# A change to a kernel

A Trainium2 kernel in Tile for eight cores. Each change is traced through the code before it is run; then its result is given, and at the end why.

## The reference

~~~python
import numpy as np
import jax
import jax.numpy as jnp
def _softmax(x, axis=-1):
    return jax.nn.softmax(x, axis=axis)
def _gelu(x):
    return jax.nn.gelu(x, approximate=True)
def _silu(x):
    return jax.nn.silu(x)
def _sigmoid(x):
    return jax.nn.sigmoid(x)
def _layernorm(x, axis=-1, eps=1e-05):
    m = jnp.mean(x, axis=axis, keepdims=True)
    v = jnp.var(x, axis=axis, keepdims=True)
    return (x - m) / jnp.sqrt(v + eps)
def _scatter_add(tgt, idx, src, axis=0):
    return tgt.at[idx].add(src)
def _segment_sum(src, seg, n):
    return jax.ops.segment_sum(src, seg, n)
kernel_name = 'mk_cond_resid_d2_seqx_r2_7f5997'
def setup_float32(seed: int=0):
    np.random.seed(seed)
    _w = jnp.asarray
    def _rec_inputs():
        import jax
        import jax.numpy as jnp
        _rk = jax.random.key(0)
        x = -0.000125 + 0.9999 * jax.random.normal(jax.random.fold_in(_rk, 1), (8, 512, 512), jnp.float32)
        _lenS = 512 - jax.random.randint(jax.random.fold_in(_rk, 7), (8,), 0, max(1, 512 // 4) + 1, jnp.int32)
        _lenS2 = 512 - jax.random.randint(jax.random.fold_in(_rk, 8), (8,), 0, max(1, 512 // 4) + 1, jnp.int32)
        cond_1024 = 0.00513981 + 1.0024 * jax.random.normal(jax.random.fold_in(_rk, 11), (8, 512), jnp.float32)
        return (x, cond_1024)
    x, cond_1024 = _rec_inputs()
    def _L0_cond_setup():
        import jax, jax.numpy as jnp
        import numpy as np
        IN_FEATURES = 512
        OUT_FEATURES = 512
        BATCH = 32
        SEQ = 512
        EPS = 1e-08
        key = jax.random.key(0)
        k1, k2, k3 = jax.random.split(key, 3)
        Efou = jax.random.normal(k1, (BATCH, SEQ, IN_FEATURES), dtype=jnp.float32)
        y = jax.random.normal(k2, (BATCH, IN_FEATURES), dtype=jnp.float32)
        weight = jax.random.normal(k3, (IN_FEATURES, OUT_FEATURES), dtype=jnp.float32)
        return {'Efou': Efou, 'y': y, 'weight': weight}
    _L0_cond_all = _L0_cond_setup()
    _L0_cond_in = {k: v for k, v in _L0_cond_all.items() if k in ('weight',)}
    del _L0_cond_all
    def _L1_cond_setup():
        import jax, jax.numpy as jnp
        import numpy as np
        EPS = 1e-08
        key = jax.random.key(0)
        ks = jax.random.split(key, 8)
        B, S, D, H = (8, 1024, 512, 512)
        scale = 1.0 / np.sqrt(D)
        return {'input_seq': jax.random.normal(ks[0], (B, S, D), dtype=jnp.float32), 'initial_hidden': jax.random.normal(ks[1], (B, H), dtype=jnp.float32), 'W_f': jax.random.normal(ks[2], (H, D), dtype=jnp.float32) * scale, 'b_f': jnp.zeros((H,), dtype=jnp.float32), 'W_i': jax.random.normal(ks[3], (H, D), dtype=jnp.float32) * scale, 'b_i': jnp.zeros((H,), dtype=jnp.float32), 'W_h': jax.random.normal(ks[4], (H, D), dtype=jnp.float32) * scale, 'b_h': jnp.zeros((H,), dtype=jnp.float32)}
    _L1_cond_all = _L1_cond_setup()
    _L1_cond_in = {k: v for k, v in _L1_cond_all.items() if k in ('W_f', 'b_f', 'W_i', 'b_i', 'W_h', 'b_h')}
    del _L1_cond_all
    return {'x': x, 'cond_1024': cond_1024, 'L0_cond_weight': _L0_cond_in['weight'], 'L1_cond_W_f': _L1_cond_in['W_f'], 'L1_cond_b_f': _L1_cond_in['b_f'], 'L1_cond_W_i': _L1_cond_in['W_i'], 'L1_cond_b_i': _L1_cond_in['b_i'], 'L1_cond_W_h': _L1_cond_in['W_h'], 'L1_cond_b_h': _L1_cond_in['b_h']}
def reference_float32(x, cond_1024, L0_cond_weight, L1_cond_W_f, L1_cond_b_f, L1_cond_W_i, L1_cond_b_i, L1_cond_W_h, L1_cond_b_h):
    import jax
    import jax.numpy as jnp
    def _L0_cond_ref(Efou, y, weight):
        import jax, jax.numpy as jnp
        import numpy as np
        IN_FEATURES = 512
        OUT_FEATURES = 512
        BATCH = 32
        SEQ = 512
        EPS = 1e-08
        scale = 1.0 / np.sqrt(np.float32(weight.shape[0]))
        ys = y * scale
        d = jax.lax.rsqrt(jnp.einsum('bi,io->bo', ys * ys, weight * weight) + EPS)
        out = jnp.einsum('bsi,io->bso', Efou * ys[:, None, :], weight) * d[:, None, :]
        return out
    def _L1_cond_ref(input_seq, initial_hidden, W_f, b_f, W_i, b_i, W_h, b_h):
        import jax, jax.numpy as jnp
        import numpy as np
        EPS = 1e-08
        forget_gate = jax.nn.sigmoid(jnp.einsum('bsd,hd->bsh', input_seq, W_f) + b_f)
        input_gate = jax.nn.sigmoid(jnp.einsum('bsd,hd->bsh', input_seq, W_i) + b_i)
        gate_sum = forget_gate + input_gate + EPS
        forget_norm = forget_gate / gate_sum
        input_norm = input_gate / gate_sum
        candidate = jnp.einsum('bsd,hd->bsh', input_seq, W_h) + b_h
        new_info = input_norm * candidate
        log_ret = jnp.log(forget_norm + EPS)
        log_cumprod = jnp.cumsum(log_ret, axis=1)
        B, _, H = log_cumprod.shape
        padded = jnp.concatenate([jnp.zeros((B, 1, H), dtype=log_cumprod.dtype), log_cumprod], axis=1)
        scaling = jnp.exp(log_cumprod[:, -1:, :] - padded[:, :-1, :])
        hidden = jnp.cumsum(scaling * new_info, axis=1)
        hidden = hidden + jnp.exp(log_cumprod) * initial_hidden[:, None, :]
        return hidden
    x = x + _L0_cond_ref(x, cond_1024, L0_cond_weight)
    x = x + _L1_cond_ref(x, cond_1024, L1_cond_W_f, L1_cond_b_f, L1_cond_W_i, L1_cond_b_i, L1_cond_W_h, L1_cond_b_h)
    return x
_drawn_inputs = setup_float32
def setup_float32(seed=0):
    import zlib
    import numpy as np
    out = dict(_drawn_inputs(seed))
    spreads = {'L1_cond_b_f': (0.0, 0.8), 'L1_cond_b_i': (0.0, 0.8), 'L1_cond_b_h': (0.0, 0.8)}
    factors = {'L1_cond_W_f': 6.228, 'L1_cond_W_i': 7.557, 'L1_cond_W_h': 4.47}
    for name, (base, spread) in spreads.items():
        noise = np.random.default_rng([zlib.crc32(name.encode()), seed]).standard_normal(out[name].shape)
        drawn = base * np.exp(spread * noise) if base else spread * noise
        out[name] = jnp.asarray(drawn.astype(out[name].dtype))
    for name, factor in factors.items():
        out[name] = (out[name] * factor).astype(out[name].dtype)
    return out
def setup_inputs():
    return {k: jnp.asarray(v).astype(jnp.bfloat16) for k, v in setup_float32(0).items()}
def reference(**inputs):
    out = reference_float32(**{k: v.astype(jnp.float32) for k, v in inputs.items()})
    return jax.tree.map(lambda v: v.astype(jnp.bfloat16), out)
~~~

## The kernel

This version passes the check below.

~~~python
import math
from concourse import mybir
import concourse.bass as bass
from concourse.libnrt import (
    PhysicalAddress,
    get_dma_mask_from_physical,
    logical_to_physical_core_id,
)
ACT = mybir.ActivationFunctionType
OP = mybir.AluOpType
ET = mybir.EngineType
BF = mybir.dt.bfloat16
F32 = mybir.dt.float32
F16 = mybir.dt.float16
GATES = ("L1_cond_W_f", "L1_cond_W_i", "L1_cond_W_h")
EPS = 1e-8
BIG = 1e23
SCALE = 2.0**-63
P = 128
S = 512
D = 512
HC = 256
NH = D // HC
CORES = 8
DIE = 4
NT = D // P
INV = (2, 3)
FIRST = range(8)
ORDER = (0, 2, 1, 3)
def input_shard_spec():
    b = ("core_a", "core_b", "hbm")
    gate = (("core_a", "core_b"), "hbm")
    return {"x": (b, None, None), "cond_1024": (b, None), **{w: gate for w in GATES}}
def _target(arm):
    base = arm.logical - arm.logical % CORES
    return [
        logical_to_physical_core_id(base + r, arm.node_id_4, trn_type="TRN2")
        for r in range(CORES)
    ]
def _sem(n, rank):
    return 11 + FIRST.index(n) if n in FIRST and rank >= DIE else 3 + n
def _engines(arm, phys, ranks):
    return sum(bin(get_dma_mask_from_physical(phys[r], phys[0])).count("1") for r in ranks)
def kernel(tc, ins, outs):
    nc = tc.nc
    out = outs[0]
    x, cond, W = ins["x"], ins["cond_1024"], ins["L0_cond_weight"]
    gate_w = [ins[w] for w in GATES]
    gate_b = [ins["L1_cond_b_f"], ins["L1_cond_b_i"], ins["L1_cond_b_h"]]
    V, A, G, T = nc.vector, nc.scalar, nc.gpsimd, nc.tensor
    with (
        tc.sbuf_pool(name="sb", bufs=1) as sb,
        tc.tile_pool(name="ps", bufs=1, space=bass.MemoryType.PSUM) as ps,
    ):
        def t(name, shape, dt=BF):
            return sb.tile(shape, dt, name=name)
        def bank(tag, bufs):
            def make(name, shape=(P, 512), dt=F32):
                return ps.tile(list(shape), dt, name=name, tag=tag, bufs=bufs)
            return make
        atile, gtile = bank("a", 4), bank("g", 4)
        crow = t("crow", [NT, P])
        cbn = t("cbn", [P, 3 * NT])
        gn = t("gn", [P, 3, 2 * P])
        xn = t("xn", [P, 4, D])
        wn = t("wn", [P, 4, D])
        xv = x[0].rearrange("(c p) i -> p c i", p=P)
        wv = W.rearrange("(k p) o -> p k o", p=P)
        nc.sync.dma_start(out=xn[:, 0:2], in_=xv[:, 0:2])
        nc.sync.dma_start(out=crow[:], in_=cond.rearrange("u (k q) -> (u k) q", q=P))
        nc.sync.dma_start(out=xn[:, 2:4], in_=xv[:, 2:4])
        nc.sync.dma_start(out=wn[:, 0:1], in_=wv[:, 0:1])
        for g in range(3):
            nc.sync.dma_start(out=gn[:, g], in_=gate_w[g][:, :])
        for ks in (slice(1, 2), slice(2, 4)):
            nc.sync.dma_start(out=wn[:, ks], in_=wv[:, ks])
        for g in range(3):
            nc.sync.dma_start(out=cbn[:, g * NT : (g + 1) * NT], in_=gate_b[g].rearrange("(k q) -> q k", q=P))
        ident = t("ident", [P, P])
        ones = t("ones", [P, 512])
        epsc = t("epsc", [P, 1], F32)
        h0 = t("h0", [P, NT], F32)
        cb = t("cb", [P, 3 * NT], F32)
        nb = t("nb", [P, 3 * NT], F32)
        ys = t("ys", [P, NT], F32)
        mine = [t(f"mine{g}", [P, 2 * P]) for g in range(3)]
        every = [t(f"every{g}", [P, CORES, 2 * P]) for g in range(3)]
        xT = t("xT", [P, 4, S])
        ws = t("ws", [P, 4, D])
        wsq = t("wsq", [P, 4, D])
        dl = t("dl", [P, NT], F32)
        tot = t("tot", [P, 3], F32)
        dd = t("dd", [P, NT], F32)
        x1T = t("x1T", [P, 4, S])
        x1m = t("x1m", [P, 2, S])
        dh0 = t("dh0", [P, NT, P])
        pieces = [(hh, st) for hh in range(NH) for st in range(4)]
        big = [t(f"big{n}", [P, CORES, HC]) for n in range(len(pieces))]
        res = [t(f"res{n}", [P, HC]) for n in range(len(pieces))]
        rT = [t(f"rT{st}", [P, D]) for st in range(4)]
        tri = [t(f"tri{hh}", [P, P]) for hh in range(NH)]
        low = t("low", [P, P])
        pre = [t(f"pre{hh}", [P, 2, S + 1], F32) for hh in range(NH)]
        ep = [t(f"ep{hh}", [P, 2, S]) for hh in range(NH)]
        H = [
            dict(
                ab=t(f"ab{n}", [P, 2, S], BF if n in INV else F32),
                q=t(f"q{n}", [P, S]),
                u=t(f"u{n}", [P, S]),
                w=t(f"w{n}", [P, S], F32),
                sF=t(f"sF{n}", [P, 2, S], F32),
                lgF=t(f"lgF{n}", [P, 2, S], F32),
                pre=pre[n // 2][:, n % 2],
                ar=t(f"ar{n}", [P, S], F32),
                ic=t(f"ic{n}", [P, S]),
                cc=t(f"cc{n}", [P, S]),
                er=t(f"er{n}", [P, S]),
                ep=ep[n // 2][:, n % 2],
                rn=t(f"rn{n}", [P, S]),
            )
            for n in range(NT)
        ]
        with (
            tc.collective(
                replica_groups=[list(range(CORES))],
                shared_outs=[b[:] for b in every + big],
                sems=3 + len(pieces) + len(FIRST) + 1,
            ) as cc,
            tc.manual_schedule(engines={ET.PE, ET.Activation, ET.DVE, ET.Pool}),
        ):
            A.preload_act_table_set("natural_log_exp_and_others")
            G.memset(ident[:], 0.0)
            G.affine_select(out=ident[:], in_=ident[:], compare_op=OP.not_equal, fill=1.0, base=0, pattern=[[-1, P]], channel_multiplier=1)
            V.memset(ones[:], 1.0)
            V.memset(epsc[:], EPS)
            for n in range(NT):
                V.memset(H[n]["pre"][:, 0:1], 0.0)
            V.memset(low[:], SCALE)
            all_k = [ones, low]
            for hh in range(NH):
                G.affine_select(out=tri[hh][:], in_=all_k[hh][:, 0:P], compare_op=OP.is_ge, fill=0.0, base=0, pattern=[[1, P]], channel_multiplier=-1)
            warm = atile("warm")
            def warmup(n):
                for _ in range(n):
                    T.matmul(warm[:], ones[:, 0:P], ones[:], start=True, stop=True)
            xp = [gtile(f"xp{k}", (P, 512), BF) for k in range(4)]
            def x_half(k, cs):
                for c in cs:
                    T.transpose(xp[k][:, c * P : (c + 1) * P], xn[:, c, k * P : (k + 1) * P], ident[:])
            mp = []
            def g_turn(g, make):
                mp.append(make(f"mp{g}", (P, 2 * P), BF))
                for k in range(2):
                    T.transpose(mp[g][:, k * P : (k + 1) * P], gn[:, g, k * P : (k + 1) * P], ident[:])
            def share(g, eng):
                eng(mine[g][:], mp[g][:])
                cc.remote_dma_broadcast_einops(every[g][:], mine[g][:], remote_sem=cc.sems[g], repeat="R p f -> S p R f")
            def scaled(k):
                V.tensor_scalar(ws[:, k], wn[:, k], ys[:, k : k + 1], None, OP.mult)
            warmup(4)
            for k in range(4):
                x_half(k, (0, 1))
            ccp = atile("ccp", (P, NT), BF)
            T.transpose(ccp[:], crow[:], ident[0:NT, 0:NT])
            V.tensor_scalar(ys[:], ccp[:], 1.0 / math.sqrt(D), None, OP.mult)
            V.tensor_copy(h0[:], ccp[:])
            x_half(0, (2, 3))
            V.tensor_copy(xT[:, 0, :], xp[0][:])
            x_half(1, (2, 3))
            g_turn(0, atile)
            share(0, V.tensor_copy)
            for k in (2, 3):
                x_half(k, (2, 3))
            A.activation(ws[:, 0], wn[:, 0], ACT.Identity, scale=ys[:, 0:1])
            V.tensor_copy(xT[:, 1, :], xp[1][:])
            A.copy(xT[:, 2, :], xp[2][:])
            scaled(1)
            A.activation(wsq[:, 1], wn[:, 1], ACT.Square, scale=ys[:, 1:2])
            G.tensor_tensor(wsq[:, 0], ws[:, 0], ws[:, 0], OP.mult)
            x1p = [atile(f"x1p{o}") for o in range(4)]
            def mix(k, o):
                T.matmul(x1p[o][:], ws[:, k, o * P : (o + 1) * P], xT[:, k, :], start=(k == 0), stop=(k == 3))
            for o in range(4):
                mix(0, o)
            g_turn(1, gtile)
            share(1, A.copy)
            A.copy(xT[:, 3, :], xp[3][:])
            for o in range(4):
                mix(1, o)
            for k in (2, 3):
                scaled(k)
            for k in (2, 3):
                V.tensor_tensor(wsq[:, k], ws[:, k], ws[:, k], OP.mult)
            mix(2, 0)
            vps = gtile("vps")
            for q in range(4):
                for v in range(4):
                    T.matmul(vps[:, v : v + 1], wsq[:, q, v * P : (v + 1) * P], ones[:, 0:1], start=(q == 0 and v == 0), stop=(q == 3 and v == 3))
            mix(3, 0)
            for o in (1, 2, 3):
                mix(2, o)
                mix(3, o)
            A.activation(dl[:], vps[:, 0:NT], ACT.Ln, bias=epsc[:])
            A.activation(dd[:], dl[:], ACT.Exp, scale=-0.5)
            for o in (1, 3):
                A.activation(x1m[:, o // 2], x1p[o][:], ACT.Identity, scale=dd[:, o : o + 1])
            for o in (0, 2):
                V.scalar_tensor_tensor(x1T[:, o], x1p[o][:], dd[:, o : o + 1], xT[:, o], OP.mult, OP.add)
            V.tensor_tensor(x1T[:, 1], x1m[:, 0], xT[:, 1], OP.add)
            def gate(p, g, n, ks):
                for k in ks:
                    w = every[g][:, 2 * n + k // 2, (k % 2) * P : (k % 2 + 1) * P]
                    T.matmul(p[:], w, x1T[:, k], start=(k == ORDER[0]), stop=(k == ORDER[-1]))
            def bias(g, n):
                return cb[:, g * NT + n : g * NT + n + 1]
            def sigmoid(p, g, n):
                A.activation(H[n]["ab"][:, g], p[:], ACT.Sigmoid, bias=bias(g, n))
            def sums(n):
                h = H[n]
                V.scalar_tensor_tensor(h["sF"][:, 0], h["ab"][:, 0], EPS, h["ab"][:, 1], OP.add, OP.add)
                V.scalar_tensor_tensor(h["sF"][:, 1], h["sF"][:, 0], EPS, h["ab"][:, 0], OP.mult, OP.add)
            def exps(p, g, n):
                A.activation(H[n]["ab"][:, g], p[:], ACT.Exp, scale=-1.0, bias=nb[:, g * NT + n : g * NT + n + 1])
            def invert(n):
                ab = H[n]["ab"][:]
                V.tensor_scalar(ab, ab, BIG, 1.0, OP.min, OP.add)
            def widen(n):
                V.tensor_scalar(H[n]["u"][:], H[n]["ab"][:, 1], EPS, 1.0, OP.mult, OP.add)
            def product(n):
                V.tensor_tensor(H[n]["q"][:], H[n]["ab"][:, 0], H[n]["u"][:], OP.mult)
            def scale_b(n):
                G.tensor_scalar(H[n]["w"][:], H[n]["ab"][:, 1], 1.0 / EPS, 0.0, OP.mult, OP.add)
            def sum_b(n):
                H[n]["s"] = gtile(f"s{n}")
                T.matmul(H[n]["s"][:], ident[:], H[n]["ab"][:, 1], start=True, stop=False)
            def sum_q(n):
                T.matmul(H[n]["s"][:], ident[:], H[n]["q"][:], start=False, stop=True)
            def sum_F(n):
                G.tensor_tensor(H[n]["sF"][:, 1], H[n]["q"][:], H[n]["w"][:], OP.add)
            def log_s(n):
                A.activation(H[n]["lgF"][:, 0], H[n]["s"][:], ACT.Ln, scale=SCALE, accum_out=tot[:, 0:1] if n == 3 else None)
            def log_F(n):
                A.activation(H[n]["lgF"][:, 1], H[n]["sF"][:, 1], ACT.Ln, scale=EPS * SCALE, accum_out=tot[:, 1:2] if n == 3 else None)
            def logs(n):
                h = H[n]
                A.activation(h["lgF"][:], h["sF"][:], ACT.Ln)
            def prefix(n, lo=0, hi=S):
                h = H[n]
                first = h["pre"][:, lo : lo + 1] if lo else 0.0
                V.tensor_tensor_scan(h["pre"][:, 1 + lo : 1 + hi], h["lgF"][:, 1, lo:hi], h["lgF"][:, 0, lo:hi], first, OP.add, OP.subtract)
            def cand(n):
                h = H[n]
                cp = atile(f"cp{n}")
                gate(cp, 2, n, ORDER)
                return cp
            def cand_dve(n, cp, lo=0, hi=S):
                h = H[n]
                V.scalar_tensor_tensor(h["ic"][:, lo:hi], cp[:, lo:hi], bias(2, n), h["ab"][:, 0 if n in INV else 1, lo:hi], OP.add, OP.mult)
            def cand_act(n, cp, lo=0, hi=S):
                A.activation(H[n]["cc"][:, lo:hi], cp[:, lo:hi], ACT.Identity, bias=bias(2, n))
            def cand_pool(n, lo=0, hi=S):
                h = H[n]
                G.tensor_tensor(h["ic"][:, lo:hi], h["cc"][:, lo:hi], h["ab"][:, 0, lo:hi], OP.mult)
            def argument(n, eng, lo=0, hi=S):
                h = H[n]
                eng.tensor_tensor(h["ar"][:, lo:hi], h["pre"][:, lo:hi], h["lgF"][:, 0, lo:hi], OP.add)
            def decay(n, lo=0, hi=S):
                h = H[n]
                A.activation(h["er"][:, lo:hi], h["ar"][:, lo:hi], ACT.Exp, scale=-1.0, bias=tot[:, 2:3] if n == 3 else h["pre"][:, S : S + 1])
            def weigh(n, lo=0, hi=S):
                h = H[n]
                V.tensor_tensor(h["rn"][:, lo:hi], h["ic"][:, lo:hi], h["er"][:, lo:hi], OP.mult)
            def carry(hh, lo=0, hi=S):
                A.activation(ep[hh][:, :, lo:hi], pre[hh][:, :, 1 + lo : 1 + hi], ACT.Exp)
            ops = {}
            def base(hh, st):
                op = ops[hh, st] = gtile(f"op{hh}{st}", (P, HC))
                for ht in range(2):
                    T.matmul(op[:, ht * P : (ht + 1) * P], x1T[:, 2 * hh + ht, st * P : (st + 1) * P], ident[:], start=(ht == 0), stop=False)
            def carried(hh, st, stop=False):
                op = ops[hh, st]
                for ht in range(2):
                    n = 2 * hh + ht
                    T.matmul(op[:, ht * P : (ht + 1) * P], H[n]["ep"][:, st * P : (st + 1) * P], dh0[:, n], start=False, stop=(stop and ht == 1))
            def head(hh, st):
                base(hh, st)
                carried(hh, st)
            def tail(hh, st, *ks):
                for k in ks or range(st + 1):
                    T.matmul(ops[hh, st][:], (tri[hh] if k == st else all_k[hh])[:, 0:P], rT[k][:, hh * HC : (hh + 1) * HC], start=False, stop=(k == st))
            def place(n):
                hh, st = pieces[n]
                return out[:, st * P : (st + 1) * P, hh * HC : (hh + 1) * HC].rearrange("b p o -> p b o")
            def send(n):
                for arm in tc.SwitchCoreId([ET.Pool], n=512):
                    if arm.logical % CORES == 0:
                        if n == 1:
                            nc.gpsimd.dma_start(out=place(n)[:, 0], in_=res[n][:])
                        continue
                    phys = _target(arm)
                    to = PhysicalAddress.from_phys(phys[0], node_id=arm.node_id_4)
                    rank = arm.logical % CORES
                    cc.remote_dma(
                        big[n][:, rank],
                        res[n][:],
                        remote_sem=cc.sems[_sem(n, rank)],
                        local_sem=cc.sems[-1],
                        pid=to.pnc,
                        routing_id=to.rid,
                        dma_engine_mask=get_dma_mask_from_physical(int(arm) % 128, phys[0]),
                    )
                    if n == len(pieces) - 1:
                        cc.wait_inc(
                            cc.sems[-1],
                            len(pieces) * _engines(arm, phys, [rank]),
                            acquire_for_writing=[r[:] for r in res],
                            block_collective=True,
                        )
            rt = {}
            def banks(hh, *groups):
                for sts in groups:
                    bank = atile(f"rt{hh}{sts[0]}", (P, len(sts), HC), BF)
                    for j, st in enumerate(sts):
                        rt[hh, st] = bank[:, j]
            def turn(hh, *sts):
                for ht in range(2):
                    for st in sts:
                        T.transpose(rt[hh, st][:, ht * P : (ht + 1) * P], H[2 * hh + ht]["rn"][:, st * P : (st + 1) * P], ident[:])
            def turned(hh, st, evac):
                evac(rT[st][:, hh * HC : (hh + 1) * HC], rt[hh, st])
            def piece(hh, st, eng):
                n = 4 * hh + st
                eng(res[n][:], ops[hh, st][:])
                send(n)
            def gates(n, fn):
                gp = [gtile(f"gp{n}{g}") for g in range(2)]
                for g in range(2):
                    gate(gp[g], g, n, ORDER)
                    if fn:
                        fn(gp[g], g, n)
                return gp
            gp = [gtile(f"gp0{g}") for g in range(2)]
            for g in range(2):
                cc.wait_inc(cc.sems[g], 16, acquire=[every[g][:]])
                gate(gp[g], g, 0, ORDER[:1])
            g_turn(2, gtile)
            share(2, V.tensor_copy)
            cc.wait_inc(cc.sems[2], 16, acquire=[every[2][:]])
            V.tensor_tensor(x1T[:, 3], x1m[:, 1], xT[:, 3], OP.add)
            for k in ORDER[1:]:
                for g in range(2):
                    gate(gp[g], g, 0, [k])
            V.tensor_copy(cb[:], cbn[:])
            V.tensor_scalar(nb[:], cbn[:], -1.0, None, OP.mult)
            for n in range(NT):
                V.tensor_scalar(dh0[:, n], ident[:], h0[:, n : n + 1], None, OP.mult)
            A.preload_act_table_set("sigmoid_and_others")
            kept = []
            def keep_warm(n):
                kept.append(gtile(f"keep{len(kept)}"))
                for _ in range(n):
                    T.matmul(kept[-1][:], ones[:, 0:P], ones[:], start=True, stop=True)
            for g in range(2):
                sigmoid(gp[g], g, 0)
            sums(0)
            gates(1, sigmoid)
            sums(1)
            A.preload_act_table_set("natural_log_exp_and_others")
            cps = [cand(0)]
            cand_dve(0, cps[0])
            gp = {n: gates(n, None) for n in INV}
            cps += [cand(n) for n in (1, 2)]
            logs(0)
            logs(1)
            prefix(0)
            argument(0, G)
            prefix(1)
            argument(1, G, 0, P)
            argument(1, G, P, S)
            for n in INV:
                for g in range(2):
                    exps(gp[n][g], g, n)
            one, two, three, four, rest = (0, P), (P, 2 * P), (2 * P, 3 * P), (3 * P, S), (2 * P, S)
            copy = V.tensor_copy
            invert(2)
            scale_b(2)
            widen(2)
            product(2)
            sum_F(2)
            sum_b(2)
            decay(0)
            decay(1, *one)
            cand_dve(1, cps[1])
            for n in range(2):
                weigh(n, *one)
            carry(0, *one)
            banks(0, (0, 1), (2, 3))
            turn(0, 0)
            head(0, 0)
            sum_q(2)
            decay(1, P, S)
            carry(0, P, 3 * P)
            invert(3)
            scale_b(3)
            turned(0, 0, copy)
            tail(0, 0)
            sum_b(3)
            widen(3)
            for n in range(2):
                weigh(n, P, S)
            piece(0, 0, A.copy)
            product(3)
            sum_F(3)
            turn(0, 1, 2, 3)
            for st in (1, 2, 3):
                turned(0, st, copy)
            head(0, 1)
            tail(0, 1)
            sum_q(3)
            log_s(2)
            log_F(2)
            piece(0, 1, A.copy)
            log_s(3)
            prefix(2)
            head(0, 2)
            tail(0, 2)
            cps.append(cand(3))
            base(0, 3)
            tail(0, 3, 0, 1, 2)
            log_F(3)
            argument(2, G, *one)
            piece(0, 2, A.copy)
            carry(0, *four)
            carried(0, 3)
            tail(0, 3, 3)
            G.tensor_tensor(tot[:, 2:3], tot[:, 1:2], tot[:, 0:1], OP.subtract)
            for part in (two, three, four):
                argument(2, G, *part)
            prefix(3, *one)
            argument(3, V, *one)
            for n in (3, 2):
                cand_dve(n, cps[n], *one)
            for n in INV:
                decay(n, *one)
            for n in (3, 2):
                weigh(n, *one)
            piece(0, 3, A.copy)
            carry(1, *one)
            prefix(3, *two)
            argument(3, G, *two)
            banks(1, (0,))
            keep_warm(1)
            turn(1, 0)
            head(1, 0)
            turned(1, 0, copy)
            tail(1, 0)
            cand_act(2, cps[2], P, S)
            cand_pool(2, *two)
            cand_dve(3, cps[3], *two)
            prefix(3, *three)
            argument(3, G, *three)
            for n in INV:
                decay(n, *two)
                weigh(n, *two)
            prefix(3, *four)
            piece(1, 0, A.copy)
            carry(1, *two)
            cand_pool(2, *three)
            cand_pool(2, *four)
            keep_warm(1)
            banks(1, (1,), (2,), (3,))
            turn(1, 1)
            head(1, 1)
            tail(1, 1, 0)
            turned(1, 1, copy)
            cand_dve(3, cps[3], *three)
            tail(1, 1, 1)
            for n in INV:
                decay(n, *three)
            piece(1, 1, A.copy)
            for n in INV:
                weigh(n, *three)
            argument(3, V, *four)
            cand_dve(3, cps[3], *four)
            base(1, 2)
            tail(1, 2, 0, 1)
            turn(1, 2)
            base(1, 3)
            tail(1, 3, 0, 1)
            carry(1, *three)
            turned(1, 2, copy)
            carried(1, 2)
            tail(1, 2, 2)
            tail(1, 3, 2)
            for n in INV:
                decay(n, *four)
                weigh(n, *four)
            piece(1, 2, A.copy)
            carry(1, *four)
            turn(1, 3)
            carried(1, 3)
            turned(1, 3, copy)
            tail(1, 3, 3)
            piece(1, 3, A.copy)
            for arm in tc.SwitchCoreId([ET.Pool, ET.SP], n=512):
                if arm.logical % CORES:
                    continue
                phys = _target(arm)
                for n in range(len(pieces)):
                    view = place(n)
                    if n != 1:
                        nc.sync.dma_start(out=view[:, 0], in_=res[n][:])
                    for ranks in (range(1, DIE), range(DIE, CORES)) if n in FIRST else (range(1, CORES),):
                        lo, hi = ranks[0], ranks[-1] + 1
                        cc.wait_inc(cc.sems[_sem(n, lo)], _engines(arm, phys, ranks), acquire=[big[n][:, lo:hi]])
                        nc.sync.dma_start(out=view[:, lo:hi], in_=big[n][:, lo:hi])
~~~

## The check

Each version is built for the chip and then run in the instruction-level simulator with its race detector on. The run must end, and the outputs must be finite and agree with the reference within bounds. A version can fail by a data race, a semaphore race, a deadlock, NaN or inf, wrong values, a read of memory that it has not written, or a refusal by the build. The simulator fills memory that was never written with NaN and refuses most reads of bytes that still belong to an earlier tile. Tile gives a tile its slot at its first write; tiles of one tag take their slots in the order in which the code first writes them, while other ready work may be reordered; a deadlock over slots is found when the kernel is built.

## Change 1, to the kernel above

~~~diff
--- before.py
+++ after.py
@@ -14,8 +14,10 @@
 F16 = mybir.dt.float16
 GATES = ("L1_cond_W_f", "L1_cond_W_i", "L1_cond_W_h")
 EPS = 1e-8
-BIG = 1e23
-SCALE = 2.0**-63
+SHIFT = 101
+UNIT = 2.0**-SHIFT
+BIG = 1e23 * UNIT
+SCALE = 2.0**38
 P = 128
 S = 512
 D = 512
@@ -24,7 +26,7 @@
 CORES = 8
 DIE = 4
 NT = D // P
-INV = (2, 3)
+ON_PE = (2, 3)
 FIRST = range(8)
 ORDER = (0, 2, 1, 3)
 def input_shard_spec():
@@ -98,13 +100,13 @@
         big = [t(f"big{n}", [P, CORES, HC]) for n in range(len(pieces))]
         res = [t(f"res{n}", [P, HC]) for n in range(len(pieces))]
         rT = [t(f"rT{st}", [P, D]) for st in range(4)]
-        tri = [t(f"tri{hh}", [P, P]) for hh in range(NH)]
+        tri = t("tri", [P, P])
         low = t("low", [P, P])
         pre = [t(f"pre{hh}", [P, 2, S + 1], F32) for hh in range(NH)]
         ep = [t(f"ep{hh}", [P, 2, S]) for hh in range(NH)]
         H = [
             dict(
-                ab=t(f"ab{n}", [P, 2, S], BF if n in INV else F32),
+                ab=t(f"ab{n}", [P, 2, S]),
                 q=t(f"q{n}", [P, S]),
                 u=t(f"u{n}", [P, S]),
                 w=t(f"w{n}", [P, S], F32),
@@ -136,9 +138,7 @@
             for n in range(NT):
                 V.memset(H[n]["pre"][:, 0:1], 0.0)
             V.memset(low[:], SCALE)
-            all_k = [ones, low]
-            for hh in range(NH):
-                G.affine_select(out=tri[hh][:], in_=all_k[hh][:, 0:P], compare_op=OP.is_ge, fill=0.0, base=0, pattern=[[1, P]], channel_multiplier=-1)
+            G.affine_select(out=tri[:], in_=low[:], compare_op=OP.is_ge, fill=0.0, base=0, pattern=[[1, P]], channel_multiplier=-1)
             warm = atile("warm")
             def warmup(n):
                 for _ in range(n):
@@ -213,19 +213,13 @@
                     T.matmul(p[:], w, x1T[:, k], start=(k == ORDER[0]), stop=(k == ORDER[-1]))
             def bias(g, n):
                 return cb[:, g * NT + n : g * NT + n + 1]
-            def sigmoid(p, g, n):
-                A.activation(H[n]["ab"][:, g], p[:], ACT.Sigmoid, bias=bias(g, n))
-            def sums(n):
-                h = H[n]
-                V.scalar_tensor_tensor(h["sF"][:, 0], h["ab"][:, 0], EPS, h["ab"][:, 1], OP.add, OP.add)
-                V.scalar_tensor_tensor(h["sF"][:, 1], h["sF"][:, 0], EPS, h["ab"][:, 0], OP.mult, OP.add)
             def exps(p, g, n):
                 A.activation(H[n]["ab"][:, g], p[:], ACT.Exp, scale=-1.0, bias=nb[:, g * NT + n : g * NT + n + 1])
             def invert(n):
                 ab = H[n]["ab"][:]
-                V.tensor_scalar(ab, ab, BIG, 1.0, OP.min, OP.add)
+                V.tensor_scalar(ab, ab, BIG, UNIT, OP.min, OP.add)
             def widen(n):
-                V.tensor_scalar(H[n]["u"][:], H[n]["ab"][:, 1], EPS, 1.0, OP.mult, OP.add)
+                V.tensor_scalar(H[n]["u"][:], H[n]["ab"][:, 1], EPS / UNIT, 1.0, OP.mult, OP.add)
             def product(n):
                 V.tensor_tensor(H[n]["q"][:], H[n]["ab"][:, 0], H[n]["u"][:], OP.mult)
             def scale_b(n):
@@ -233,17 +227,17 @@
             def sum_b(n):
                 H[n]["s"] = gtile(f"s{n}")
                 T.matmul(H[n]["s"][:], ident[:], H[n]["ab"][:, 1], start=True, stop=False)
+            def add_s(n):
+                H[n]["s"] = H[n]["sF"][:, 0]
+                V.tensor_tensor(H[n]["s"], H[n]["q"][:], H[n]["ab"][:, 1], OP.add)
             def sum_q(n):
                 T.matmul(H[n]["s"][:], ident[:], H[n]["q"][:], start=False, stop=True)
             def sum_F(n):
                 G.tensor_tensor(H[n]["sF"][:, 1], H[n]["q"][:], H[n]["w"][:], OP.add)
             def log_s(n):
-                A.activation(H[n]["lgF"][:, 0], H[n]["s"][:], ACT.Ln, scale=SCALE, accum_out=tot[:, 0:1] if n == 3 else None)
+                A.activation(H[n]["lgF"][:, 0], H[n]["s"] if n not in ON_PE else H[n]["s"][:], ACT.Ln, scale=SCALE, accum_out=tot[:, 0:1] if n == 3 else None)
             def log_F(n):
                 A.activation(H[n]["lgF"][:, 1], H[n]["sF"][:, 1], ACT.Ln, scale=EPS * SCALE, accum_out=tot[:, 1:2] if n == 3 else None)
-            def logs(n):
-                h = H[n]
-                A.activation(h["lgF"][:], h["sF"][:], ACT.Ln)
             def prefix(n, lo=0, hi=S):
                 h = H[n]
                 first = h["pre"][:, lo : lo + 1] if lo else 0.0
@@ -255,7 +249,7 @@
                 return cp
             def cand_dve(n, cp, lo=0, hi=S):
                 h = H[n]
-                V.scalar_tensor_tensor(h["ic"][:, lo:hi], cp[:, lo:hi], bias(2, n), h["ab"][:, 0 if n in INV else 1, lo:hi], OP.add, OP.mult)
+                V.scalar_tensor_tensor(h["ic"][:, lo:hi], cp[:, lo:hi], bias(2, n), h["ab"][:, 0, lo:hi], OP.add, OP.mult)
             def cand_act(n, cp, lo=0, hi=S):
                 A.activation(H[n]["cc"][:, lo:hi], cp[:, lo:hi], ACT.Identity, bias=bias(2, n))
             def cand_pool(n, lo=0, hi=S):
@@ -287,7 +281,7 @@
                 carried(hh, st)
             def tail(hh, st, *ks):
                 for k in ks or range(st + 1):
-                    T.matmul(ops[hh, st][:], (tri[hh] if k == st else all_k[hh])[:, 0:P], rT[k][:, hh * HC : (hh + 1) * HC], start=False, stop=(k == st))
+                    T.matmul(ops[hh, st][:], (tri if k == st else low)[:], rT[k][:, hh * HC : (hh + 1) * HC], start=False, stop=(k == st))
             def place(n):
                 hh, st = pieces[n]
                 return out[:, st * P : (st + 1) * P, hh * HC : (hh + 1) * HC].rearrange("b p o -> p b o")
@@ -351,41 +345,50 @@
                 for g in range(2):
                     gate(gp[g], g, 0, [k])
             V.tensor_copy(cb[:], cbn[:])
-            V.tensor_scalar(nb[:], cbn[:], -1.0, None, OP.mult)
+            V.tensor_scalar(nb[:], cbn[:], -1.0, -SHIFT * math.log(2.0), OP.mult, OP.add)
             for n in range(NT):
                 V.tensor_scalar(dh0[:, n], ident[:], h0[:, n : n + 1], None, OP.mult)
-            A.preload_act_table_set("sigmoid_and_others")
             kept = []
             def keep_warm(n):
                 kept.append(gtile(f"keep{len(kept)}"))
                 for _ in range(n):
                     T.matmul(kept[-1][:], ones[:, 0:P], ones[:], start=True, stop=True)
             for g in range(2):
-                sigmoid(gp[g], g, 0)
-            sums(0)
-            gates(1, sigmoid)
-            sums(1)
-            A.preload_act_table_set("natural_log_exp_and_others")
-            cps = [cand(0)]
-            cand_dve(0, cps[0])
-            gp = {n: gates(n, None) for n in INV}
-            cps += [cand(n) for n in (1, 2)]
-            logs(0)
-            logs(1)
+                exps(gp[g], g, 0)
+            gates(1, exps)
+            cps = {}
+            def prepare(n):
+                invert(n)
+                scale_b(n)
+                widen(n)
+                product(n)
+                sum_F(n)
+            prepare(0)
+            add_s(0)
+            gp = gates(2, None)
+            cps[0] = cand(0)
+            exps(gp[0], 0, 2)
+            prepare(1)
+            add_s(1)
+            log_s(0)
+            exps(gp[1], 1, 2)
+            log_F(0)
             prefix(0)
             argument(0, G)
+            log_s(1)
+            log_F(1)
+            gates(3, exps)
+            cps[1], cps[2] = cand(1), cand(2)
+            cand_dve(0, cps[0])
             prefix(1)
-            argument(1, G, 0, P)
-            argument(1, G, P, S)
-            for n in INV:
-                for g in range(2):
-                    exps(gp[n][g], g, n)
             one, two, three, four, rest = (0, P), (P, 2 * P), (2 * P, 3 * P), (3 * P, S), (2 * P, S)
             copy = V.tensor_copy
+            argument(1, G, *one)
             invert(2)
-            scale_b(2)
             widen(2)
             product(2)
+            argument(1, G, P, S)
+            scale_b(2)
             sum_F(2)
             sum_b(2)
             decay(0)
@@ -424,7 +427,7 @@
             prefix(2)
             head(0, 2)
             tail(0, 2)
-            cps.append(cand(3))
+            cps[3] = cand(3)
             base(0, 3)
             tail(0, 3, 0, 1, 2)
             log_F(3)
@@ -440,7 +443,7 @@
             argument(3, V, *one)
             for n in (3, 2):
                 cand_dve(n, cps[n], *one)
-            for n in INV:
+            for n in ON_PE:
                 decay(n, *one)
             for n in (3, 2):
                 weigh(n, *one)
@@ -459,7 +462,7 @@
             cand_dve(3, cps[3], *two)
             prefix(3, *three)
             argument(3, G, *three)
-            for n in INV:
+            for n in ON_PE:
                 decay(n, *two)
                 weigh(n, *two)
             prefix(3, *four)
@@ -475,10 +478,10 @@
             turned(1, 1, copy)
             cand_dve(3, cps[3], *three)
             tail(1, 1, 1)
-            for n in INV:
+            for n in ON_PE:
                 decay(n, *three)
             piece(1, 1, A.copy)
-            for n in INV:
+            for n in ON_PE:
                 weigh(n, *three)
             argument(3, V, *four)
             cand_dve(3, cps[3], *four)
@@ -492,7 +495,7 @@
             carried(1, 2)
             tail(1, 2, 2)
             tail(1, 3, 2)
-            for n in INV:
+            for n in ON_PE:
                 decay(n, *four)
                 weigh(n, *four)
             piece(1, 2, A.copy)
~~~

### Trace

1. The diff, in order.
 - Constants: `SHIFT`, `UNIT`, `BIG = 1e23 * UNIT`, `SCALE = 2.0**38`; `INV` becomes `ON_PE`.
 - `tri` becomes one [128,128] tile; `ab0` and `ab1` become bf16; `all_k` goes; one `affine_select` reads `low`.
 - `sigmoid`, `sums`, `logs` go; `invert`, `widen` take `UNIT`; `add_s` is new and writes `sF[:, 0]`; `log_s` picks its operand.
 - `cand_dve` always reads `ab[:, 0]`; `tail` uses `tri` or `low`.
 - `nb` gains `-SHIFT * math.log(2.0)`; the sigmoid table preload and the second log/exp preload go.
 - Main body: heads 0 and 1 go through `exps`/`prepare`/`add_s`/`log_s`/`log_F`; `gates(2, None)`, `cand(0)`, `gates(3, exps)`, `cand(1)`, `cand(2)` interleave with them; `cps` becomes a dict; loops are renamed.

2. Names. Are any removed names still used? `for n in INV` occurred in the two removed gate lines and the later decay/weigh loops; the later ones all read `ON_PE`. `cand_dve` and the `ab` dtype lost their tests. `all_k` was used only by the `affine_select` loop and `tail`, both rewritten. `cps[0]` to `cps[3]` are set before `cand_dve` or `cand_act` reads them. `gp = gates(2, None)` returns a list, read as `gp[0]`, `gp[1]`. For n = 0, 1 `H[n]["s"]` is already an access pattern; for 2, 3 it is a tile that `log_s` slices. No dangling name.

3. Algebra. Let a = 1+e^(-zf), b = 1+e^(-zi). `exps` adds -101·ln 2 to the exponent, so after `invert` `ab` holds a·2^-101 and b·2^-101. `widen` gives 1 + b'·EPS/UNIT = 1 + EPS·b. `product` gives a'(1+EPS·b), and `add_s` gives b'+q' = 2^-101(a+b+EPS·ab). `sum_F` gives q'+b'/EPS, which times EPS is b'+EPS·q'. `log_F` minus `log_s` is therefore ln of forget_norm, up to the reference's own EPS, with SCALE and UNIT cancelling. The input share is a/s: `ic` carries a', `er` carries 1/(2^38·s'), so `rn` is short by 2^38. `tail` multiplies by `low` = 2^38 for all heads, `tri` included. Does any half still see ones? Both halves of `rT` go through the same `tri`/`low`, so the factor is uniform. `base` and `carried` use `ident` and `dh0`, neither of which carries it. The scales agree.

4. Range. Does the shift overflow or vanish? `BIG` is about 3.9e-8, UNIT about 3.9e-31, a normal bf16. A large positive z sends the exponential towards 0, and UNIT is then added, so no log of zero. u reaches about 1e15, q' about 4e7, `w` about 3.9. The Ln argument for s' spans 2·2^-63 to about 1.1e19; for F, EPS·SCALE·w at the low end is about 2^-63. Old heads 2 and 3 gave 2·2^-63 and 1e38·2^-63, the same interval since 2^38·2^-101 = 2^-63. `er` is at most about 2^62, finite in bf16; `ic` goes down to about 1e-31 times the candidate, still normal for ordinary values. EPS/UNIT is 2.5e22, an fp32 immediate. No inf or NaN, and `tri`'s zeros meet finite data.

5. Precision. Heads 0 and 1 had fp32 sigmoids; now they have bf16 `ab`, `q`, `u`. Do numerator and denominator drift apart in the cumulative sum? `add_s` and `sum_F` read the same rounded `q`, and `ab[:, 1]` directly or through the fp32 `w`, and write fp32 `sF`, so the ratio stays near or below one and rounding behaves as random noise per step. The other half of the output already uses exactly this rounding (PE summed the same bf16 values in fp32). The total error grows modestly. The printed check gives no bound, so a small risk stays open.

6. Tag "g", four slots. First-write order: …, `vps`, `gp00`, `gp01`, `mp2`, `gp10`, `gp11`, `gp20`, `gp21`, `gp30`, `gp31`, `s2`, `op00`, `s3`, `op01`, …. `gp10` can follow the release of `vps` (read by the `dl` Ln), `gp11` that of `mp2` (copied in `share(2)`), `gp20`/`gp21` those of `gp00`/`gp01` (read by the first two `exps`). `gp30`/`gp31` need `gp10`/`gp11`, read by `gates(1, exps)`, whose ACT instructions stand earlier. `s2` needs `gp20`, read by `exps(gp[0], 0, 2)`, also earlier. No writer depends on a later reader.

7. Tag "a", four slots. `cp0`, `cp1`, `cp2` replace `x1p` tiles already read. `cp0` waits unread until `cand_dve(0, cps[0])`, after `cp2` is written: three live, one spare for `rt00`. The second `rt` bank comes in `turn(0, 1, 2, 3)`, after both `cand_dve` 0 and 1. Fine.

8. Queue cycles. ACT: exps 0, exps 1, exps(gp20), log_s(0), exps(gp21), log_F(0), log_s(1), log_F(1), exps 3. DVE: invert/widen/product/add_s of 0, then of 1, `prefix(0)`, `cand_dve(0)`, `prefix(1)`, `invert(2)`. Pool: scale_b, sum_F of 0, then of 1, `argument(0)`, then the `argument(1)` pieces around `scale_b(2)`. `log_s(0)` needs `add_s(0)`, which needs only exps 0. `log_F(1)` needs `sum_F(1)`, ahead of `argument(0)` on Pool. `prefix(0)` needs `log_F(0)`, behind exps(gp21), which needs PE's `gates(2)`. PE's `gates(3)` needs slots freed by step 6. Every edge points backward in code order, so no cycle.

9. First reads and overwrites. For n = 0, 1 `log_s(n)` reads `sF[:, 0]` after `add_s(n)`; `log_F(n)` reads `sF[:, 1]` after `sum_F(n)`. `invert` rewrites `ab` in place before `scale_b`, `widen`, `product`, `sum_b` and `cand_dve`; nothing rewrites it later. `decay(0)` and `decay(1)` take `pre[:, S:S+1]` after the whole prefix. Tile tracks these tiles and generates the waits, in-place and same-engine ones included.

10. Legality and tables. The Pool ops touch SBUF only (`w`, `q`, `sF`, `ab`), as the Trainium skill requires of GpSimd and PSUM. `add_s` has two SBUF inputs starting at partition 0. Does removing the preloads leave Exp or Ln without a table? The Trainium skill's ScalarE page lists exp and ln together in `natural_log_exp_and_others`, loaded at the top, and puts copy and identity in every set. Closed. SBUF shrinks: `ab0` and `ab1` halve and a `tri` goes. No semaphore count or send moves.

11. Weighing: the riskiest new access is `log_s` on `sF[:, 0]` for heads 0 and 1, closed by `add_s` before it; the riskiest number is bf16 gates on those heads, sharing the rounding of heads 2 and 3. No fault stands on the printed lines, so the forecast is a pass, with a small remainder for wrong values.

Verdict before the run: it passes the check (chance of passing: 87 in 100).

### Result

The version passed the check.

## Why change 1 passed

A near version produced NaN or inf:

~~~text
concourse.bass_interp.WorkerFailure: Worker process crashed during simulation: 3 (exit code 1), 5 (exit code 1)
Worker 3 raised bass_rust.NonfiniteError: dt.float32@gp00_322_set:[[512, 128], [1, 512]]_acted has 1 nonfinite elements, 0.00152587890625%
(The other workers' errors are in this exception's `raised`, and on stderr.)
~~~

From that version to this one:

~~~diff
--- before.py
+++ after.py
@@ -15,6 +15,8 @@
 GATES = ("L1_cond_W_f", "L1_cond_W_i", "L1_cond_W_h")
 EPS = 1e-8
-BIG = 1e23
-SCALE = 2.0**-63
+SHIFT = 101
+UNIT = 2.0**-SHIFT
+BIG = 1e23 * UNIT
+SCALE = 2.0**38
 P = 128
 S = 512
@@ -216,7 +218,7 @@
             def invert(n):
                 ab = H[n]["ab"][:]
-                V.tensor_scalar(ab, ab, BIG, 1.0, OP.min, OP.add)
+                V.tensor_scalar(ab, ab, BIG, UNIT, OP.min, OP.add)
             def widen(n):
-                V.tensor_scalar(H[n]["u"][:], H[n]["ab"][:, 1], EPS, 1.0, OP.mult, OP.add)
+                V.tensor_scalar(H[n]["u"][:], H[n]["ab"][:, 1], EPS / UNIT, 1.0, OP.mult, OP.add)
             def product(n):
                 V.tensor_tensor(H[n]["q"][:], H[n]["ab"][:, 0], H[n]["u"][:], OP.mult)
@@ -344,5 +346,5 @@
                     gate(gp[g], g, 0, [k])
             V.tensor_copy(cb[:], cbn[:])
-            V.tensor_scalar(nb[:], cbn[:], -1.0, None, OP.mult)
+            V.tensor_scalar(nb[:], cbn[:], -1.0, -SHIFT * math.log(2.0), OP.mult, OP.add)
             for n in range(NT):
                 V.tensor_scalar(dh0[:, n], ident[:], h0[:, n : n + 1], None, OP.mult)
~~~

The place most likely to break is the activation in `exps`: its result must be finite before `invert` clamps it with `BIG`. That clamp is a later DVE operation and cannot help the activation's own output.

The near version has `nb` as plain `-1.0` times the bias, so the exponential exceeds the fp32 maximum (about 3.4e38) once the biased gate value lies below about -88.7. The message reports one nonfinite element in `gp00..._acted`: 0.00152587890625% of 128 × 512 = 65,536 values is one. This is the `exps` result on `gp00`, the forget gate of head 0: the diff leaves the call `exps(gp[g], g, 0)` as it is, and no other activation reads `gp00`. Worker 5's error is not printed.

The line that prevents it is `-SHIFT * math.log(2.0)` in `nb`. It lowers every exponent by about 70.0, moving the overflow point to about -158.7. `UNIT`, `BIG`, `EPS / UNIT` and `SCALE = 2.0**38` carry the same 2^-101 or its inverse, so the log difference is unchanged.

The base kernel used `Sigmoid` for heads 0 and 1 and unshifted `exps` for heads 2 and 3, whose values evidently stayed below overflow. The deciding rule comes from the message: a nonfinite activation result stops the run, even though a `min` follows. On a chip the clamp might have absorbed it; not run.

The trace in hindsight. The forecast was right. Step 3 decided the scaling and step 4 the range after the clamp, and their numbers hold on recount. Step 4 concluded "No inf" without testing the exponential itself against fp32 overflow before `min`, and step 11 named `log_s` on `sF[:, 0]` as the riskiest access, so the risk the near version met was never examined.

Step 8 is false in "the `argument(1)` pieces around `scale_b(2)`": both pieces, `*one` and `P, S`, stand before `scale_b(2)` on Pool. Its no-cycle finding still holds. The pass settles the doubt left open in step 5 about bf16 gates, for these inputs in the simulator.

To carry over. Where a sigmoid is replaced by a bare exponential with a later clamp, check the exponential's own result against the fp32 maximum for the widest gate values, since the clamp comes after the value is checked.
